# A change to a kernel

A Trainium2 kernel in raw Bass. Each change is traced through the code before it is run; then its result is given, and at the end why.

## The inputs

From the reference program:

~~~python
kernel_name = 'mk_flamingo_gated_d1_seqx_r4_dd8f09'
~~~

The reference program's inputs, by name, type and shape:

~~~text
x: float32 [8, 256, 256]
ctx_1024: float32 [8, 120, 256]
g_xattn: float32 [1]
g_ffn: float32 [1]
L0_xattn_Wq: float32 [256, 16, 16]
L0_xattn_Wk: float32 [256, 4, 16]
L0_xattn_Wv: float32 [256, 4, 16]
L0_xattn_Wo: float32 [16, 256]
L0_ffn_gate_w: float32 [8, 256]
L0_ffn_gate_up_proj: float32 [8, 2048, 256]
L0_ffn_down_proj: float32 [8, 256, 1024]
~~~

## The kernel

This version passes the check below. Parts that the changes do not touch are left out, as marked.

~~~python
from contextlib import ExitStack
import numpy as np
import concourse.bass as bass
from concourse import mybir
F32 = mybir.dt.float32
F32R = mybir.dt.float32r
BF16 = mybir.dt.bfloat16
I32 = mybir.dt.int32
U32 = mybir.dt.uint32
ALU = mybir.AluOpType
ACT = mybir.ActivationFunctionType
AX = mybir.AxisListType
P = 128
B, S, D = 8, 256, 256
A = 120
KVH, GROUPS, HD = 4, 4, 16
E, I = 8, 1024
T = B * S
NT = T // P
TB = S // P
KC = D // P
HR = 2 * HD
EPS = 1e-5
NBLK = (2 * T + E * (P - 1)) // P
NCOL = NBLK + 5
FULL = 2 * T // P
PAIRS = (FULL - 1) // 2
HALF = I // 2
JH = HALF // P
GU = KC * 2 * I
DN = (I // P) * D
RING = 4
CODES = 8 * (E - 2) + 7
PIECE = GU // 2
CHUNK = 512
assert DN == PIECE
CAP = T + P
SLOTS = E * CAP // P
META = E
XW = D + E + 2
RSTD, SHIFT = E, E + 1
KEEP = 16
HO = HD + 1
OW = KVH * HO
SETS = ((0, 1), (2, 3), (4, 5), (6,), (7,))
KEYS = ((0, 1), (1, 4), (4, 8))
SET_OF = {b: g for g, s in enumerate(SETS) for b in s}
ENDS = {s[-1]: g for g, s in enumerate(SETS)}
NS = len(SETS)
OT_AT = TB * OW
RANK_AT = KVH * A
KO = KVH * HD + E
INV_AT = D + E
PICKS = 2 * TB
DEPTH = 4
BY_POOL = 2
WOG_AT = 160
CONSTS = {}
def _const_columns():
    at = 0
    for name, n in (("ident", P), ("kcos", A), ("ksin", A), ("rope", S), ("before", P), ("prio", E),
                    ("base", E), ("limits", E * NT), ("earlier", E * E), ("blocks", NCOL),
                    ("first", E), ("alone", E), ("second", E), ("place", P), ("begin", SLOTS + 1), ("token", NT),
                    ("filler", 1)):
        CONSTS[name] = (at, at + n)
        at += n
    return at
NCONST = _const_columns()
NKV = 2 * KC * P + KC * KVH * HD + KC * E + 2
NWQ = KC * GROUPS * P
def build_program(nc, x_d, xT_d, ctx_d, kvw_d, wq_d, wo_d, woT_d, gu_d, dn_d, const_d, out_d):
    rows_d = nc.dram_tensor("rows_scratch", (T + P, XW), F32, kind="Internal").ap()
    ctx = ExitStack()
    with ctx:
        def sb(name, shape, dt=F32):
            return ctx.enter_context(nc.sbuf_tensor(name, shape, dt))
        def sem(name):
            return ctx.enter_context(nc.semaphore(name))
        x = sb("x", [P, NT, XW])
        xT_all = sb("xT_all", [P, KC, T])
        const = sb("const", [P, NCONST])
# ... lines 82 to 86 left out
        wqc = sb("wqc", [P, KC, P])
        ones = sb("ones", [P, P])
        area = sb("area", [P, KC * B * A])
        ctxT = area[:, :].rearrange("p (k n) -> p k n", k=KC)
        route = sb("route", [P, 4 * A])
        ktmp = route[:, :].rearrange("p (b a) -> p b a", b=4)
        v = sb("v", [A, B, KVH, HO])
        stats = sb("stats", [P, NT, 6])
        stats2 = sb("stats2", [P, NT, 6])
        mv = sb("mv", [P, NT, 2])
        mv2 = sb("mv2", [P, NT, 2])
        rs = sb("rs", [P, NT])
        vareps = sb("vareps", [P, 4, 2 * TB])
        mean_rstd = sb("mean_rstd", [P, 2, 2 * TB])
        expo = sb("expo", [P, 1])
        qrot = sb("qrot", [P, 2, S])
        negmax = sb("negmax", [P, TB, KVH])
        shift = sb("shift", [P, TB, KVH])
        rden = sb("rden", [P, TB, KVH])
        on = sb("on", [P, TB, KVH, HD])
        heads = sb("heads", [P, NWQ])
        raw_wq = heads[:, :].rearrange("p (c g n) -> p c g n", c=KC, g=GROUPS)
        wq = raw_wq[:, :, 0, :]
        probsT = heads[0:A, :].rearrange("a (h s) -> a h s", h=KVH)
        oT = sb("oT", [KO, S])
        tg = sb("tg", [P, 2])
        top = sb("top", [P, NT, E])
        ties = sb("ties", [P, NT, 2, E])
        best = sb("best", [P, 2 * TB, 1])
        pick = route[:, 0:2 * NT * E].rearrange("p (t k e) -> p t k e", k=2, e=E)
        prod, wpart = (route[:, a:a + 4 * TB * E].rearrange("p (t k e) -> p t k e", k=2, e=E)
                       for a in (2 * NT * E, 2 * NT * E + 4 * TB * E))
        gaps = sb("gaps", [P, NT, 2])
        odds = sb("odds", [P, NT, 2])
        den = sb("den", [P, 1])
        weight = sb("weight", [P, 2])
# ... lines 123 to 128 left out
        slot, place = slot_f[:, 0, :, :], slot_f[:, 1, :, :]
# ... lines 130 to 139 left out
        piece_code = sb("piece_code", [P, 2, E])
        tabf = sb("tabf", [P, 4, NCOL])
        tab = sb("tab", [P, 5, NCOL], I32)
        last_block = sb("last_block", [P, 1], I32)
        count_area = area[:, 0:E * NT]
        by_block = area[:, E * NT:E * NT + NCOL * E].rearrange("p (s e) -> p s e", e=E)
        by_base = area[:, E * NT + NCOL * E:E * NT + 2 * NCOL * E].rearrange("p (s e) -> p s e", e=E)
        by_piece = area[:, E * NT + 2 * NCOL * E:E * NT + 4 * NCOL * E].rearrange("p (n s e) -> p n s e", n=2, e=E)
        wraw = sb("wraw", [P, GU + DN])
        gu = sb("gu", [P, 2, 2, GU], F32R)
        dn = sb("dn", [P, 2, 2, DN], F32R)
        early = gu[:, 1, :, :].rearrange("p q n -> p (q n)").bitcast(F32)
        kbd = early[:, 0:B * KVH * A].rearrange("p (b h a) -> p b h a", b=B, h=KVH)
        krot = early[:, B * KVH * A:B * (KVH + 1) * A].rearrange("p (b a) -> p b a", b=B)
        probs = early[:, B * (KVH + 1) * A:(B * (KVH + 1) + 2 * TB * KVH) * A]\
            .rearrange("p (q j h a) -> p q j h a", q=2, j=TB, h=KVH)
        hits = dn[:, 1, :, :].rearrange("p q n -> p (q n)").bitcast(F32)
        at = DEPTH * PICKS * (SLOTS + 1)
        upto = hits[:, 0:at].rearrange("p (q i n) -> p q i n", q=DEPTH, i=PICKS)
        places = [hits[:, at + q * PICKS * P:at + (q + 1) * PICKS * P] for q in range(DEPTH - 1)]
        assert at + (DEPTH - 1) * PICKS * P <= 2 * DN
        at = E * NT + 2 * NCOL * E
        places.append(area[:, at:at + PICKS * P])
        at_place = [ap.rearrange("p (i n) -> p i n", i=PICKS) for ap in places]
        at += 2 * NCOL * E
        from_begin = area[:, at:at + SLOTS + 1]
        assert at + SLOTS + 1 <= KC * B * A and PICKS * P <= 2 * NCOL * E
        late = xT_all[:, :, :].rearrange("p k n -> p (k n)")
        at = 0
        xg = late[:, at:at + 2 * XW].rearrange("p (q n) -> p q n", q=2)
        at += 2 * XW
        meta = late[:, at:at + KEEP * META]
        at += KEEP * META
        xs = late[:, at:at + D]
        at += D
        y = late[:, at:at + RING * D].rearrange("p (r d) -> p r d", r=RING)
        at += RING * D
        silu = late[:, at:at + I].rearrange("p (q n) -> p q n", q=2)
        at += I
        h = late[:, at:at + I].rearrange("p (q n) -> p q n", q=2)
        assert at + I <= KC * T
        xT = sb("xT", [P, 2, 2, KC, P], F32R)
        hT = sb("hT", [P, 2, 2, JH * P], F32R)
        misc = ctx.enter_context(nc.psum_tensor("misc", [P, 512], F32))
        qbank = ctx.enter_context(nc.psum_tensor("qbank", [P, 512], F32))
        sc = ctx.enter_context(nc.psum_tensor("sc", [P, TB, 512], F32))
        pT = ctx.enter_context(nc.psum_tensor("pT", [P, TB, 512], F32))
        att = ctx.enter_context(nc.psum_tensor("att", [P, TB, 512], F32))
        bank = [misc[:, :], qbank[:, :]] + [sc[:, i, :] for i in range(TB)] + [pT[:, i, :] for i in range(TB)] + [att[:, i, :] for i in range(TB)]
        o_ps = misc[:, 0:TB * OW].rearrange("p (j h d) -> p j h d", j=TB, h=KVH)
        oT_ps = misc[0:KO, OT_AT:OT_AT + S]
        def score_ps(j):
            return sc[:, j, 0:KVH * A].rearrange("p (h a) -> p h a", h=KVH)
        inv_ps = att[:, 0, INV_AT:INV_AT + SLOTS + 1]
        rank_ps = sc[:, 0, RANK_AT:RANK_AT + 4 * E].rearrange("p (t e) -> p t e", e=E)
        def c(name, n=P):
            a, b = CONSTS[name]
            return const[0:n, a:b]
        ident = c("ident")
        const_in, masks_in, wkv_in, wq_in, wo_in, woT_in = (
            sem(n) for n in ("const_in", "masks_in", "wkv_in", "wq_in", "wo_in", "woT_in"))
        ctx_in = [sem(f"ctx_in{g}") for g in range(3)]
        xT_in = [sem(f"xT_in{g}") for g in range(4)]
        x_in = [sem(f"x_in{b}") for b in range(B)]
        dve_step, pool_step, fills = sem("dve_step"), sem("pool_step"), sem("fills")
        wq_summed, col_psum, wq_ready, gc_ready, wog_psum, wo_ready, tanh_ready = (
            sem(n) for n in ("wq_summed", "col_psum", "wq_ready", "gc_ready", "wog_psum", "wo_ready", "tanh_ready"))
        k_psum, krot_ready, kbd_ready, v_psum, v_ready = (sem(n) for n in ("k_psum", "krot_ready", "kbd_ready", "v_psum", "v_ready"))
        moments1, moments2, rs_ready, rstd2_ready = (
            sem(n) for n in ("moments1", "moments2", "rs_ready", "rstd2_ready"))
        q_psum, qrot_ready, s_psum, shift_ready, exp_done = (
            sem(n) for n in ("q_psum", "qrot_ready", "s_psum", "shift_ready", "exp_done"))
        pT_psum, pT_copied, o_psum, on_ready, oT_psum, oT_ready, att_psum, top_done, x2_ready = (
            sem(n) for n in ("pT_psum", "pT_copied", "o_psum", "on_ready", "oT_psum", "oT_ready", "att_psum",
# ... lines 214 to 217 left out
        hits_ready, last_hits, upto_ready, inverted, token_at_ready, rows_out, rows_filler, out_init, zero_out = (
            sem(n) for n in ("hits_ready", "last_hits", "upto_ready", "inverted", "token_at_ready", "rows_out", "rows_filler",
                             "out_init", "zero_out"))
# ... lines 221 to 233 left out
        def gu_part(where, part, col, n):
            flat = gu[:, :, :, :].rearrange("p s q n -> p (s q n)")
            return flat[:, bass.ds(where * (2 * GU) + (part * GU + col), n)]
        def dn_part(where, part, col, n):
            flat = dn[:, :, :, :].rearrange("p s q n -> p (s q n)")
            return flat[:, bass.ds(where * (2 * DN) + (part * DN + col), n)]
        def piece_of(where, part, p):
            return gu_part(where, part, p * PIECE, PIECE) if p < 2 else dn_part(where, part, 0, DN)
        def chunk_of(part, p, n):
            if p < 2:
                return gu[:, 0, part, p * PIECE + n * CHUNK:p * PIECE + (n + 1) * CHUNK]
            return dn[:, 0, part, n * CHUNK:(n + 1) * CHUNK]
        def tiles_of(g):
            return TB * SETS[g][0], TB * (SETS[g][-1] + 1)
        x_v = x_d[0:T, :].rearrange("(t p) d -> p t d", p=P)
        SPAN = 2 * S
        EARLY_CONST = CONSTS["before"][0]
        def load_xT(eng, g):
            eng.dma_start(xT_all[:, :, SPAN * g:SPAN * (g + 1)], xT_d[:, :, SPAN * g:SPAN * (g + 1)])\
               .then_inc(xT_in[g], 16)
        def load_x(eng, b):
            eng.dma_start(x[:, TB * b:TB * b + TB, :], x_v[:, TB * b:TB * b + TB, :]).then_inc(x_in[b], 16)
# ... lines 256 to 263 left out
            def load_piece(q):
                e, p = divmod(q, 3)
                if e >= 1:
                    sp.wait_ge(w_lo, q - 2)
                src = gu_d[e][:, p * PIECE:(p + 1) * PIECE] if p < 2 else dn_d[e]
                sp.dma_start(wraw[:, p * PIECE:(p + 1) * PIECE], src).then_inc(w_in[p], 16)
# ... lines 270 to 285 left out
            def store_rows(g):
                a, z = TB * SETS[g][0], TB * (SETS[g][-1] + 1)
                sp.wait_ge(row_ready, g + 1)
                sp.wait_ge(rstd2_ready, z)
                sp.dma_start(rows_v[:, a:z, :], x[:, a:z, :]).then_inc(rows_out, 16)
# ... lines 291 to 306 left out
        def _(pool):
            nc.gpsimd.memset(ones[:, :], 1.0).then_inc(fills, 1)
            nc.gpsimd.memset(ones_bf[:, :], 1.0).then_inc(fills, 1)
            nc.gpsimd.memset(expo[:, :], -0.5).then_inc(fills, 1)
            nc.gpsimd.memset(v[:, :, :, :], 1.0).then_inc(fills, 1)
            nc.gpsimd.memset(kbd[:, 0:4, :, :], 0.0).then_inc(fills, 1)
            nc.gpsimd.memset(kbd[:, 4:8, :, :], 0.0).then_inc(fills, 1)
            pool.sem_inc(y_free, RING)
            pool.wait_ge(fills, 6)
            def split_low(e, p):
                pool.wait_ge(w_hi, 3 * e + (p + 1))
                where = e & 1
                nc.gpsimd.tensor_tensor(piece_of(where, 1, p), wraw[:, p * PIECE:(p + 1) * PIECE],
                                        piece_of(where, 0, p), ALU.subtract).then_inc(w_lo, 1)
            def split_low_first(p):
                pool.wait_ge(w_hi, p + 1)
                for n in range(PIECE // CHUNK):
                    nc.gpsimd.tensor_tensor(chunk_of(1, p, n), wraw[:, p * PIECE + n * CHUNK:p * PIECE + (n + 1) * CHUNK],
                                            chunk_of(0, p, n), ALU.subtract).then_inc(w_lo_first, 1)
            n_step = [0]
            def power(var, b, n, out, sig):
                tmp = vareps[:, n_step[0] % 4, 0:TB * n]
                n_step[0] += 1
                nc.gpsimd.tensor_scalar(tmp, var[:, TB * b:TB * (b + n), 1], EPS, None, ALU.add).then_inc(pool_step, 1)
                pool.wait_ge(pool_step, n_step[0])
                nc.gpsimd.tensor_tensor(out, tmp, expo[:, 0:1].broadcast_to([P, TB * n]), ALU.pow).then_inc(sig, n)
            def score_scale(b, n):
                pool.wait_ge(moments1, TB * (b + n))
                power(mv, b, n, rs[:, TB * b:TB * (b + n)], rs_ready)
            def second_norm(g):
                a, n = SETS[g][0], len(SETS[g])
                pool.wait_ge(moments2, TB * (a + n))
                rstd = x[:, TB * a:TB * (a + n), D + RSTD]
                power(mv2, a, n, rstd, rstd2_ready)
                pool.wait_ge(rstd2_ready, 2 * a + n)
                tmp = mean_rstd[:, g % 2, 0:TB * n]
                n_step[0] += 1
                nc.gpsimd.tensor_tensor(tmp, mv2[:, TB * a:TB * (a + n), 0], rstd, ALU.mult).then_inc(pool_step, 1)
                pool.wait_ge(pool_step, n_step[0])
                nc.gpsimd.tensor_scalar(x[:, TB * a:TB * (a + n), D + SHIFT], tmp, -1.0, None, ALU.mult)\
                  .then_inc(rstd2_ready, n)
            def share_out(g):
                a, z = tiles_of(g)
                n = z - a
                pool.wait_ge(chosen_ready, g + 1)
                pool.wait_ge(odds_ready, g + 1)
                n_step[0] += 1
                nc.gpsimd.tensor_tensor(wpart[:, 0:n, :, :], pick[:, a:z, :, :],
                                        odds[:, a:z, :].rearrange("p t (k o) -> p t k o", o=1).broadcast_to([P, n, 2, E]),
                                        ALU.mult).then_inc(pool_step, 1)
                pool.wait_ge(pool_step, n_step[0])
                nc.gpsimd.tensor_tensor(x[:, a:z, D:D + E], wpart[:, 0:n, 0, :], wpart[:, 0:n, 1, :], ALU.add)\
                  .then_inc(row_ready, 1)
            def place_values(g):
                a, z = tiles_of(g)
                pool.wait_ge(slot_ready, g + 1)
                nc.gpsimd.tensor_tensor(
                    value[:, a:z, :], c("token")[:, a:z].rearrange("p (t o) -> p t o", o=1).broadcast_to([P, z - a, 2]),
                    place[:, a:z, :], ALU.subtract).then_inc(value_ready, 1)
                pool.wait_ge(value_ready, g + 1)
            def mark_places(b, n):
                if b >= DEPTH:
                    pool.wait_ge(inverted, b - DEPTH + 1)
                for i in range(n):
                    t, k = TB * b + i // 2, i % 2
                    ins = nc.gpsimd.tensor_scalar(at_place[b % DEPTH][:, i, :], c("place"), place[:, t, k:k + 1],
                                                  value[:, t, k:k + 1], ALU.is_equal, ALU.mult)
                ins.then_inc(hits_ready, 1)
# ... lines 375 to 397 left out
            def column(s):
                return pool.value_load(tab[0:1, 4, bass.ds(s, 1)], min_val=0, max_val=SLOTS - 1)
            def keep_index(into, s, i):
                nc.gpsimd.tensor_copy(into[:, i:i + 1], token_at[:, bass.ds(column(s), 1)]).then_inc(index_kept, 1)
            def gather(s, q, index):
                if not isinstance(s, int) or s >= 2:
                    pool.wait_ge(x_staged, s - 1)
                    pool.wait_ge(weights_kept, s - 1)
                pool.sem_inc(index_settled, 1)
                nc.gpsimd.indirect_dma_start(out=xg[:, q, :], out_offset=None, in_=rows_d,
                                             in_offset=bass.IndirectOffsetOnAxis(ap=index, axis=0))                  .then_inc(x_loaded[q], 16)
            def scatter(n, r, index):
                pool.wait_ge(y_out, n + 1)
                pool.sem_inc(index_settled, 1)
                nc.gpsimd.indirect_dma_start(
                    out=out_d, out_offset=bass.IndirectOffsetOnAxis(ap=index, axis=0),
                    in_=y[:, r, :], in_offset=None, compute_op=ALU.add).then_inc(y_added, 16)
            def middle_piece(s):
                v = pool.value_load(tab[0:1, 1, bass.ds(s, 1)], min_val=0, max_val=CODES)
                with pool.If(v > 0):
                    split_low((v >> 3) + 1, 1)
            def end_pieces(s):
                v = pool.value_load(tab[0:1, 2, bass.ds(s, 1)], min_val=0, max_val=CODES)
                with pool.If(v > 0):
                    for p in range(3):
                        with pool.If((v & (1 << p)) > 0):
                            split_low((v >> 3) + 1, p)
            def step(s, r):
                middle_piece(s)
                pool.wait_ge(index_kept, s * 2 + 4)
                here, ahead = (r + 1) % RING, (r + 2) % RING
                scatter(s - 1, r, index_out[:, r:r + 1])
                gather(s + 4, here % 2, index_in[:, here:here + 1])
                keep_index(index_out, s, here)
                keep_index(index_in, s + 5, ahead)
                end_pieces(s)
                pool.wait_ge(y_added, 16 * s)
                pool.sem_inc(y_free, 1)
# ... lines 436 to 457 left out
            SURE = (FULL - 1) // RING
# ... lines 459 to 461 left out
            def steps_while_used(s, r, n):
                used = pool.value_load(tab[0:1, 3, bass.ds(s, 1)], min_val=0, max_val=1)
                with pool.If(used > 0):
                    step(s, r)
                    if n > 1:
                        steps_while_used(s + 1, (r + 1) % RING, n - 1)
            ROUNDS = (NBLK - 1) // RING
# ... lines 469 to 478 left out
        def _(act):
            def load_ctx(g):
                a, z = KEYS[g][0] * A, KEYS[g][1] * A
                act.dma_start(ctxT[:, :, a:z], ctx_d[:, :, a:z]).then_inc(ctx_in[g], 16)
# ... lines 483 to 490 left out
            def split_high(e, p):
                act.wait_ge(w_in[p], (e + 1) * 16)
                where = e & 1
                nc.scalar.activation(piece_of(where, 0, p), wraw[:, p * PIECE:(p + 1) * PIECE],
                                     ACT.Copy).then_inc(w_hi, 1)
            def exponentials(b, j):
                act.wait_ge(shift_ready, TB * b + j + 1)
                if b >= 2:
                    act.wait_ge(pT_psum, TB * (b - 2) + j + 1)
                t = TB * b + j
                for hh in range(KVH):
                    ins = nc.scalar.activation(probs[:, b % 2, j, hh, :], score_ps(j)[:, hh, :], ACT.Exp,
                                               bias=shift[:, j, hh:hh + 1], scale=rs[:, t:t + 1])
                ins.then_inc(exp_done, 1)
            def copy_pT(b, j):
                act.wait_ge(pT_psum, TB * b + j + 1)
                if b >= 1:
                    act.wait_ge(o_psum, b)
                nc.scalar.activation(probsT[:, :, P * j:P * (j + 1)], pT[0:A, j, :].rearrange("a (h s) -> a h s", h=KVH),
                                     ACT.Copy).then_inc(pT_copied, 1)
            def copy_v(n, b0, b1, src):
                act.wait_ge(v_psum, n)
                act.wait_ge(fills, 4)
                nc.scalar.activation(v[:, b0:b1, :, 0:HD].rearrange("a b h d -> a (b h) d"),
                                     src.rearrange("a (n d) -> a n d", d=HD), ACT.Copy).then_inc(v_ready, 1)
            def place_keys(g):
                b0, b1 = KEYS[g]
                act.wait_ge(krot_ready, g + 1)
                act.wait_ge(fills, 6)
                for hh in range(KVH):
                    rows = slice(HR * hh, HR * (hh + 1))
                    ins = nc.scalar.activation(kbd[rows, b0:b1, hh, :], krot[rows, b0:b1, :], ACT.Copy)
                ins.then_inc(kbd_ready, 1)
            def copy_oT(b):
                act.wait_ge(oT_psum, b + 1)
                if b >= 1:
                    act.wait_ge(att_psum, b)
                nc.scalar.activation(oT[:, :], oT_ps, ACT.Copy).then_inc(oT_ready, 1)
            def second_odds(g):
                act.wait_ge(gap_ready, g + 1)
                act.wait_ge(rstd2_ready, 2 * SETS[g][0] + len(SETS[g]))
                for t in range(TB * SETS[g][0], TB * (SETS[g][-1] + 1)):
                    ins = nc.scalar.activation(odds[:, t, :], gaps[:, t, :], ACT.Exp, scale=x[:, t, D + RSTD:D + RSTD + 1])
                ins.then_inc(odds_ready, 1)
# ... lines 535 to 541 left out
                    copy_pT(t, 0)
                if t >= 1:
                    copy_oT(t - 1)
                if t - 2 in ENDS:
                    second_odds(ENDS[t - 2])
                if t < B:
                    copy_pT(t, 1)
                if t + 1 < B:
                    exponentials(t + 1, 0)
                    exponentials(t + 1, 1)
                if t == 0:
                    place_keys(2)
                if t < 3:
                    split_high(0, t)
            second_odds(NS - 1)
            def stage(s, q):
                act.wait_ge(x_loaded[q], 16 * ((s >> 1) + 1))
                nc.scalar.activation(xs[:, :], xg[:, q, 0:D], ACT.Identity, scale=xg[:, q, D + RSTD:D + RSTD + 1],
                                     bias=xg[:, q, D + SHIFT:D + SHIFT + 1]).then_inc(x_staged, 1)
                nc.scalar.activation(meta[:, bass.ds((s & (KEEP - 1)) * META, META)], xg[:, q, D:D + META], ACT.Copy)\
                  .then_inc(weights_kept, 1)
            def x_high(s, par):
                act.wait_ge(xT_made, s + 1)
                nc.scalar.activation(xT[:, par, 0, :, :].rearrange("p c t -> p (c t)"), bank[7][:, 0:D],
                                     ACT.Copy).then_inc(xT_hi, 1)
            def gate(s, hf):
                act.wait_ge(gu_made, 2 * s + hf + 1)
                if not isinstance(s, int) or s >= 1:
                    act.wait_ge(h_made, 2 * s + hf - 1)
                nc.scalar.activation(silu[:, hf, :], bank[2 * hf][:, :], ACT.Silu).then_inc(silu_made, 1)
            def h_high(s, hf):
                act.wait_ge(hT_made, 2 * s + hf + 1)
                nc.scalar.activation(hT[:, hf, 0, :], bank[4 + hf][:, :], ACT.Copy).then_inc(hT_hi, 1)
            def middle_piece(s):
                v = act.value_load(tab[0:1, 1, bass.ds(s, 1)], min_val=0, max_val=CODES)
                with act.If(v > 0):
                    split_high((v >> 3) + 1, 1)
            def end_pieces(s):
                v = act.value_load(tab[0:1, 2, bass.ds(s, 1)], min_val=0, max_val=CODES)
                with act.If(v > 0):
                    if not isinstance(s, int) or s >= 1:
                        act.wait_ge(y_made, s)
                    for p in range(3):
                        with act.If((v & (1 << p)) > 0):
                            split_high((v >> 3) + 1, p)
            def step(s, par, first=False):
                gate(s, 0)
                if not first:
                    h_high(s - 1, 1)
                x_high(s + 1, 1 - par)
                stage(s + 2, par)
                if not first:
                    middle_piece(s)
                gate(s, 1)
                h_high(s, 0)
                end_pieces(s)
# ... lines 598 to 605 left out
            def steps_while_used(i, u):
                s = i * 4 + (FULL - 1 + u)
                used = act.value_load(tab[0:1, 3, bass.ds(s, 1)], min_val=0, max_val=1)
                with act.If(used > 0):
                    step(s, (FULL - 1 + u) % 2)
                    if u < 3:
                        steps_while_used(i, u + 1)
# ... lines 613 to 620 left out
        def _(pe):
            wka_v, wkb_v, wv_v, gw_v = (w.rearrange("p (c n) -> p c n", c=KC) for w in (wka, wkb, wv, gw))
            def project_keys(g, to_a, to_b):
                pe.wait_ge(ctx_in[g], 16)
                if g >= 1:
                    pe.wait_ge(krot_ready, g)
                a, z = KEYS[g][0] * A, KEYS[g][1] * A
                for to, w in ((to_a, wka_v), (to_b, wkb_v)):
                    for k in range(KC):
                        mm = nc.tensor.matmul(to[:, 0:z - a], w[:, k, :], ctxT[:, k, a:z],
                                              start=(k == 0), stop=(k == KC - 1))
                mm.then_inc(k_psum, 1)
            def project_values(b0, b1, to):
                for b in range(b0, b1):
                    for k in range(KC):
                        mm = nc.tensor.matmul(to[:, (b - b0) * 64:(b - b0 + 1) * 64], ctxT[:, k, b * A:(b + 1) * A],
                                              wv_v[:, k, :], start=(k == 0), stop=(k == KC - 1))
                mm.then_inc(v_psum, 1)
            def warm_up(n):
                for _ in range(n):
                    nc.tensor.matmul(qbank[:, 0:P], ones[:, :], ones[:, :], start=True, stop=True)
            def stay_warm(n):
                for _ in range(n):
                    nc.tensor.matmul(sc[:, 1, :], ident, const[:, 0:512], start=True, stop=True)
            def project_q(g):
                pe.wait_ge(xT_in[g], 16)
                if g >= 1:
                    pe.wait_ge(qrot_ready, 2 * g)
                for k in range(KC):
                    mm = nc.tensor.matmul(qbank[:, :], wqc[:, k, :], xT_all[:, k, SPAN * g:SPAN * (g + 1)],
                                          start=(k == 0), stop=(k == KC - 1))
                mm.then_inc(q_psum, 1)
            def scores(b, j):
                if j == 0:
                    pe.wait_ge(qrot_ready, b + 1)
                    pe.wait_ge(kbd_ready, 1 if b < KEYS[0][1] else 2 if b < KEYS[1][1] else 3)
                if b >= 1:
                    pe.wait_ge(exp_done, TB * (b - 1) + j + 1)
                nc.tensor.matmul(sc[:, j, 0:KVH * A], qrot[:, b % 2, P * j:P * (j + 1)],
                                 kbd[:, b, :, :].rearrange("p h a -> p (h a)"), start=True, stop=True).then_inc(s_psum, 1)
            def transpose_probs(b, j):
                pe.wait_ge(exp_done, TB * b + j + 1)
                if b >= 1:
                    pe.wait_ge(pT_copied, TB * (b - 1) + j + 1)
                for hh in range(KVH):
                    mm = nc.tensor.transpose(pT[0:A, j, P * hh:P * (hh + 1)], probs[:, b % 2, j, hh, :], ident)
                mm.then_inc(pT_psum, 1)
            def mix_values(b, j):
                if b >= 1:
                    pe.wait_ge(oT_ready, b)
                pe.wait_ge(pT_copied, TB * b + j + 1)
                for hh in range(KVH):
                    mm = nc.tensor.matmul(o_ps[:, j, hh, :], probsT[:, hh, P * j:P * (j + 1)], v[:, b, hh, :],
                                          start=True, stop=True)
                if j == TB - 1:
                    mm.then_inc(o_psum, 1)
            def transpose_o(b):
                pe.wait_ge(on_ready, b + 1)
                for k in range(KC):
                    nc.tensor.matmul(misc[KVH * HD:KO, OT_AT:OT_AT + S], gc[:, k, :], xT_all[:, k, S * b:S * (b + 1)],
                                     start=(k == 0), stop=(k == KC - 1))
                for j in range(TB):
                    mm = nc.tensor.transpose(misc[0:KVH * HD, OT_AT + P * j:OT_AT + P * (j + 1)],
                                             on[:, j, :, :].rearrange("p h d -> p (h d)"), ident)
                mm.then_inc(oT_psum, 1)
            def attend(b, j):
                pe.wait_ge(oT_ready, b + 1)
                if b == 0:
                    pe.wait_ge(krot_ready, 3)
                    pe.wait_ge(wo_ready, 2)
                else:
                    pe.wait_ge(x2_ready, b)
                mm = nc.tensor.matmul(att[:, j, 0:D + E], oT[:, P * j:P * (j + 1)], wo[:, :], start=True, stop=True)
                if j == TB - 1:
                    mm.then_inc(att_psum, 1)
            def ranks(g):
                a, z = TB * SETS[g][0], TB * (SETS[g][-1] + 1)
# ... lines 698 to 713 left out
                nc.tensor.matmul(out, before_bf[:, :], chosen[:, a:a + wide, :].rearrange("p t e -> p (t e)"),
                                 start=False, stop=True).then_inc(rank_psum, 1)
            def invert(b, first, last):
                pe.wait_ge(hits_ready, b + 1)
                if b == B - 1:
                    pe.wait_ge(last_hits, 1)
                pe.wait_ge(upto_ready, b + 1)
                for i in range(PICKS):
                    mm = nc.tensor.matmul(inv_ps, at_place[b % DEPTH][:, i, :], upto[:, b % DEPTH, i, :],
                                          start=(b == first and i == 0), stop=(b == last and i == PICKS - 1))
                mm.then_inc(inverted, 1)
            pe.wait_ge(fills, 4)
            warm_up(12)
# ... lines 727 to 731 left out
            for k in range(KC):
                mm = nc.tensor.matmul(misc[:, 0:P], ones[:, :], wq[:, k, :], start=(k == 0), stop=(k == KC - 1))
            mm.then_inc(col_psum, 1)
            pe.wait_ge(wq_ready, 1)
            project_q(0)
            pe.wait_ge(gc_ready, 1)
            pe.wait_ge(woT_in, 16)
            for k in range(KC):
                mm = nc.tensor.matmul(misc[0:KVH * HD, WOG_AT:WOG_AT + E], woT[:, k, :], gc[:, k, :],
                                      start=(k == 0), stop=(k == KC - 1))
            mm.then_inc(wog_psum, 1)
            scores(0, 0)
            scores(0, 1)
# ... lines 745 to 788 left out
            def transpose_x(s):
                pe.wait_ge(x_staged, s + 1)
                if not isinstance(s, int) or s >= 1:
                    pe.wait_ge(xT_split, s)
                for k in range(KC):
                    mm = nc.tensor.transpose(bank[7][:, k * P:(k + 1) * P], xs[:, k * P:(k + 1) * P], ident)
                mm.then_inc(xT_made, 1)
            def expand(s, par, hf, e):
                if hf == 0:
# ... lines 798 to 802 left out
                for k in range(KC):
                    for xp, wp in ((0, 0), (0, 1), (1, 0)):
                        if hf == 0 and k == 0 and xp == 1:
                            pe.wait_ge(xT_split, s + 1)
                        for n, col in ((0, hf * HALF), (1, I + hf * HALF)):
                            mm = nc.tensor.matmul(bank[2 * hf + n][:, :], xT[:, par, xp, k, :],
                                                  gu_part(where, wp, k * 2 * I + col, HALF),
                                                  start=(k == 0 and xp == 0 and wp == 0), stop=(k == KC - 1 and xp == 1))
                mm.then_inc(gu_made, 1)
            def transpose_h(s, hf):
                pe.wait_ge(h_made, 2 * s + hf + 1)
                if not isinstance(s, int) or s >= 1:
                    pe.wait_ge(hT_split, 2 * s + hf - 1)
                for j in range(JH):
                    mm = nc.tensor.transpose(bank[4 + hf][:, j * P:(j + 1) * P], h[:, hf, j * P:(j + 1) * P], ident)
                mm.then_inc(hT_made, 1)
            def contract(s, hf, e):
                pe.wait_ge(hT_split, 2 * s + hf + 1)
# ... lines 821 to 829 left out
                if hf == 1:
                    mm.then_inc(y_made, 1)
            def expert_of(s):
                return pe.value_load(tab[0:1, 0, bass.ds(s, 1)], min_val=0, max_val=E - 1)
            def step(s, par, first=False):
                e = expert_of(s)
                expand(s, par, 0, e)
                if not first:
                    e_before = expert_of(s - 1)
                    transpose_h(s - 1, 1)
                    contract(s - 1, 0, e_before)
                transpose_x(s + 1)
                expand(s, par, 1, e)
                transpose_h(s, 0)
                if not first:
                    contract(s - 1, 1, e_before)
# ... lines 846 to 853 left out
            def steps_while_used(i, u):
                s = i * 4 + (FULL - 1 + u)
                used = pe.value_load(tab[0:1, 3, bass.ds(s, 1)], min_val=0, max_val=1)
                with pe.If(used > 0):
                    step(s, (FULL - 1 + u) % 2)
                    if u < 3:
                        steps_while_used(i, u + 1)
# ... lines 861 to 868 left out
        def _(dve):
            V = nc.vector
            n_step = [0]
            def link(ins):
                n_step[0] += 1
                ins.then_inc(dve_step, 1)
                dve.wait_ge(dve_step, n_step[0])
            def moments(b, of, into, sig):
                for t in range(TB * b, TB * b + TB):
                    V.bn_stats(of[:, t, :], x[:, t, 0:D]).then_inc(dve_step, 1)
                    n_step[0] += 1
                for t in range(TB * b, TB * b + TB):
                    dve.wait_ge(dve_step, n_step[0] - TB + 1 + t - TB * b)
                    V.bn_aggr(into[:, t, :], of[:, t, :]).then_inc(sig, 1)
            def first_moments(b):
                dve.wait_ge(x_in[b], 16)
                moments(b, stats, mv, moments1)
            def rope_keys(g):
                dve.wait_ge(k_psum, g + 1)
                b0, n = KEYS[g][0], KEYS[g][1] - KEYS[g][0]
                kr, tmp = krot[:, b0:b0 + n, :], ktmp[:, 0:n, :]
                both = lambda name: c(name).rearrange("p (o a) -> p o a", o=1).broadcast_to([P, n, A])
                by_batch = lambda j: att[:, j, 0:n * A].rearrange("p (b a) -> p b a", b=n)
                V.tensor_tensor(kr, by_batch(0), both("kcos"), ALU.mult).then_inc(dve_step, 1)
                V.tensor_tensor(tmp, by_batch(1), both("ksin"), ALU.mult).then_inc(dve_step, 1)
                n_step[0] += 2
                dve.wait_ge(dve_step, n_step[0])
                V.tensor_tensor(kr, kr, tmp, ALU.add).then_inc(krot_ready, 1)
            def rotate_q(b):
                if b % 2 == 0:
                    dve.wait_ge(q_psum, b // 2 + 1)
                if b >= 2:
                    dve.wait_ge(s_psum, TB * (b - 1))
                V.tensor_tensor(qrot[:, b % 2, :], qbank[:, S * (b % 2):S * (b % 2 + 1)], c("rope"), ALU.mult)\
                 .then_inc(qrot_ready, 1)
            def softmax_shift(b):
                dve.wait_ge(s_psum, TB * (b + 1))
                if b >= 1:
                    dve.wait_ge(exp_done, TB * b)
                link(V.tensor_reduce(negmax[:, :, :], sc[:, :, 0:KVH * A].rearrange("p j (h a) -> p j h a", h=KVH),
                                     AX.X, ALU.max, negate=True))
                dve.wait_ge(rs_ready, b + 1)
                V.tensor_tensor(shift[:, :, :], negmax[:, :, :],
                                rs[:, TB * b:TB * (b + 1)].rearrange("p (j o) -> p j o", o=1).broadcast_to([P, TB, KVH]),
                                ALU.mult).then_inc(shift_ready, TB)
            def normalise_o(b):
                dve.wait_ge(o_psum, b + 1)
                if b >= 1:
                    dve.wait_ge(oT_psum, b)
                link(V.reciprocal(rden[:, :, :], o_ps[:, :, :, HD]))
                V.tensor_tensor(on[:, :, :, :], o_ps[:, :, :, 0:HD],
                                rden[:, :, :].rearrange("p j (h o) -> p j h o", o=1).broadcast_to([P, TB, KVH, HD]),
                                ALU.mult).then_inc(on_ready, 1)
            def best_two(b):
                dve.wait_ge(att_psum, b + 1)
                for j in range(TB):
                    V.max(top[:, TB * b + j, :], att[:, j, D:D + E]).then_inc(dve_step, 1)
                    n_step[0] += 1
                dve.wait_ge(dve_step, n_step[0])
                V.tensor_tensor(ties[:, TB * b:TB * (b + 1), :, :],
                                att[:, :, D:D + E].rearrange("p j (k e) -> p j k e", k=1).broadcast_to([P, TB, 2, E]),
                                top[:, TB * b:TB * (b + 1), 0:2].rearrange("p j (k e) -> p j k e", e=1)
                                .broadcast_to([P, TB, 2, E]), ALU.is_equal).then_inc(top_done, 1)
            def choose(g):
                a, z = tiles_of(g)
# ... lines 934 to 938 left out
                def first_of(k):
                    link(V.tensor_reduce(best[:, 0:n, 0], ties[:, a:z, k, :], AX.X, ALU.max))
                    link(V.tensor_tensor(pick[:, a:z, k, :], ties[:, a:z, k, :], best[:, 0:n, :].broadcast_to([P, n, E]),
                                         ALU.is_equal))
# ... lines 943 to 948 left out
            def add_residual(b):
                rows = x[:, TB * b:TB * b + TB, 0:D]
                V.tensor_tensor(rows, att[:, :, 0:D], rows, ALU.add).then_inc(x2_ready, 1)
            def second_moments(b):
                dve.wait_ge(x2_ready, b + 1)
                moments(b, stats2, mv2, moments2)
            def logit_gap(g):
                a, z = tiles_of(g)
                V.tensor_tensor(gaps[:, a:z, :], top[:, a:z, 0:2], top[:, a:z, 0:1].broadcast_to([P, z - a, 2]),
                                ALU.subtract).then_inc(gap_ready, 1)
            def ranks_of_picks(g):
                a, z = tiles_of(g)
                n = z - a
                dve.wait_ge(rank_psum, g + 1)
                link(V.tensor_tensor(prod[:, 0:n, :, :], pick[:, a:z, :, :],
                                     rank_ps[:, 0:n, :].rearrange("p t (o e) -> p t o e", o=1).broadcast_to([P, n, 2, E]),
                                     ALU.mult))
            def slots(g):
                a, z = tiles_of(g)
                n = z - a
                whole = lambda ap, i: ap[:, i, a:z, :].rearrange("p t k -> p (t k)")
                with nc.allow_low_precision(reason="whole numbers below 2 ** 24"):
                    link(V.tensor_reduce(whole(slot_i, 0), prod[:, 0:n, :, :].rearrange("p t k e -> p (t k) e"),
                                         AX.X, ALU.add))
                link(V.tensor_scalar(whole(slot_i, 1), whole(slot_i, 0), P - 1, None, ALU.bitwise_and))
                V.tensor_copy(slot_f[:, :, a:z, :], slot_i[:, :, a:z, :]).then_inc(slot_ready, 1)
            def mark_slots(b):
                dve.wait_ge(slot_ready, SET_OF[b] + 1)
                if b >= DEPTH:
                    dve.wait_ge(inverted, b - DEPTH + 1)
                V.tensor_tensor(upto[:, b % DEPTH, :, :],
                                c("begin").rearrange("p (o n) -> p o n", o=1).broadcast_to([P, PICKS, SLOTS + 1]),
                                slot[:, TB * b:TB * (b + 1), :].rearrange("p t (k o) -> p (t k) o", o=1)
                                .broadcast_to([P, PICKS, SLOTS + 1]), ALU.is_le).then_inc(upto_ready, 1)
            def mark_last_places():
                b = B - 1
                dve.wait_ge(value_ready, NS)
                for i in range(BY_POOL, PICKS):
                    t, k = TB * b + i // 2, i % 2
                    ins = V.tensor_scalar(at_place[b % DEPTH][:, i, :], c("place"), place[:, t, k:k + 1],
                                          value[:, t, k:k + 1], ALU.is_equal, ALU.mult)
                ins.then_inc(last_hits, 1)
            def add_places(g):
                dve.wait_ge(inverted, SETS[g][-1] + 1)
                if g == 0:
                    link(V.tensor_copy(from_begin, inv_ps))
                else:
                    link(V.tensor_tensor(from_begin, inv_ps, from_begin, ALU.add))
            def find_tokens():
                add_places(NS - 1)
                V.scalar_tensor_tensor(out=token_at[:, :], in0=from_begin[:, 0:SLOTS], scalar=c("filler"),
                                       in1=from_begin[:, 1:SLOTS + 1], op0=ALU.add, op1=ALU.subtract).then_inc(token_at_ready, 1)
            def x_low(s, par):
                dve.wait_ge(xT_hi, s + 1)
                V.tensor_tensor(xT[:, par, 1, :, :].rearrange("p c t -> p (c t)"), bank[7][:, 0:D],
                                xT[:, par, 0, :, :].rearrange("p c t -> p (c t)"), ALU.subtract).then_inc(xT_split, 1)
# ... lines 1005 to 1059 left out
                    link(V.tensor_copy(before_bf[:, :], c("before")))
# ... lines 1061 to 1093 left out
            link(V.tensor_tensor(cum, c("earlier").rearrange("p (e n) -> p e n", e=E),
                                 nblk[:, :].rearrange("p (o e) -> p o e", o=1).broadcast_to([P, E, E]), ALU.mult))
# ... lines 1096 to 1117 left out
            link(V.scalar_tensor_tensor(out=piece_code[:, 0, :], in0=nblk[:, :], scalar=1.0, in1=c("alone"),
                                        op0=ALU.is_equal, op1=ALU.mult))
            link(V.tensor_tensor(piece_code[:, 0, :], piece_code[:, 0, :], c("first"), ALU.add))
            link(V.tensor_copy(piece_code[:, 1, :], c("second")))
# ... lines 1122 to 1129 left out
            def product(s, hf):
                dve.wait_ge(silu_made, 2 * s + hf + 1)
                if not isinstance(s, int) or s >= 1:
                    dve.wait_ge(hT_made, 2 * s + hf - 1)
                V.tensor_tensor(h[:, hf, :], silu[:, hf, :], bank[2 * hf + 1][:, :], ALU.mult).then_inc(h_made, 1)
            def h_low(s, hf):
                dve.wait_ge(hT_hi, 2 * s + hf + 1)
                V.tensor_tensor(hT[:, hf, 1, :], bank[4 + hf][:, :], hT[:, hf, 0, :], ALU.subtract)\
                 .then_inc(hT_split, 1)
            def weigh(s, last=False):
# ... lines 1140 to 1156 left out
                V.tensor_scalar(out, bank[6][:, 0:D], scale, None, ALU.mult).then_inc(y_out, 1)
            def step(s, par, first=False):
                product(s, 0)
                if not first:
                    h_low(s - 1, 1)
                x_low(s + 1, 1 - par)
                product(s, 1)
                h_low(s, 0)
                if not first:
                    weigh(s - 1)
# ... lines 1167 to 1170 left out
            def steps_while_used(i, u):
                s = i * 4 + (FULL - 1 + u)
                used = dve.value_load(tab[0:1, 3, bass.ds(s, 1)], min_val=0, max_val=1)
                with dve.If(used > 0):
                    step(s, (FULL - 1 + u) % 2)
                    if u < 3:
                        steps_while_used(i, u + 1)
# ... lines 1178 to 1182 left out
def shape_constants():
    out = np.zeros((P, NCONST), np.float32)
    def put(name, value):
        a, b = CONSTS[name]
        out[:, a:b] = value
    inv = (np.float32(1.0) / np.float32(10000.0) ** (np.arange(0, HD, 2, dtype=np.float32) / np.float32(HD)))
    ang = np.arange(S, dtype=np.float32)[:, None] * inv[None, :].astype(np.float32)
    cos, sin = np.cos(ang).astype(np.float32), np.sin(ang).astype(np.float32)
    row = np.arange(P) % HR
    d = row % HD
    sign = np.where(d % 2 == 0, -1.0, 1.0).astype(np.float32)[:, None]
    put("ident", np.eye(P))
    put("rope", np.where((row < HD)[:, None], cos[:, d // 2].T, sign * sin[:, d // 2].T) / np.float32(HD ** 0.5))
    put("kcos", cos[:A, d // 2].T)
    put("ksin", sign * sin[:A, d // 2].T)
    put("before", np.arange(P)[:, None] < np.arange(P)[None, :])
    put("prio", E - np.arange(E)[None, :])
    put("base", np.arange(E)[None, :] * (CAP // P))
    steps = np.where(np.arange(NT) == 0, -1, P * np.arange(NT))
    put("limits", (np.arange(E)[:, None] * CAP + steps[None, :]).reshape(1, -1))
    put("earlier", (np.arange(E)[None, :] < np.arange(E)[:, None]).reshape(1, E * E))
    put("blocks", np.arange(NCOL)[None, :])
    put("place", np.arange(P)[None, :])
    put("begin", P * np.arange(SLOTS + 1)[None, :])
    put("token", P * np.arange(NT)[None, :] + np.arange(P)[:, None] - T)
    put("filler", T + np.arange(P)[:, None])
    e = np.arange(E)
    leads = e <= E - 2
    put("first", np.where(leads, 8 * e + 1, 0)[None, :])
    put("alone", np.where(leads, 6, 0)[None, :])
    put("second", np.where(leads, 8 * e + 4, 0)[None, :])
    return out
def kernel(**inputs):
    import concourse.bacc as bacc
    from concourse.bass_utils import run_bass_kernel_spmd
    x = np.ascontiguousarray(inputs["x"]).reshape(T, D)
    ctx = np.ascontiguousarray(inputs["ctx_1024"])
    Wq, Wk, Wv, Wo = (np.ascontiguousarray(inputs[f"L0_xattn_{n}"]) for n in ("Wq", "Wk", "Wv", "Wo"))
    gate = np.ascontiguousarray(inputs["L0_ffn_gate_w"])
    gup = np.ascontiguousarray(inputs["L0_ffn_gate_up_proj"])
    down = np.ascontiguousarray(inputs["L0_ffn_down_proj"])
    g2 = np.concatenate([np.ascontiguousarray(inputs["g_xattn"]), np.ascontiguousarray(inputs["g_ffn"])])
    swap = np.arange(HD) ^ 1
    def by_chunk(a):
        return a.reshape(KC, P, -1).transpose(1, 0, 2).reshape(P, -1)
# ... lines 1228 to 1233 left out
    rows = np.zeros((T + P, XW), np.float32)
    rows[:T, :D] = x
    rows[T:, D] = 1
    arrays = {
# ... lines 1238 to 1242 left out
        "wo": np.block([[np.tile(Wo, (KVH, 1)), np.zeros((KVH * HD, E), np.float32)],
                        [np.zeros((E, D), np.float32), np.eye(E, dtype=np.float32)]]),
        "woT": by_chunk(np.tile(Wo.T, (1, KVH))).reshape(P, KC, KVH * HD),
# ... lines 1246 to 1251 left out
    aps = [nc.dram_tensor(f"in_{k}", a.shape, mybir.dt.from_np(a.dtype), kind="ExternalInput").ap() for k, a in arrays.items()]
    out = nc.dram_tensor("out", (T + P, D), F32, kind="ExternalOutput").ap()
# ... lines 1254 to 1257 left out
~~~

## The check

Each version is built for the chip and then run in the instruction-level simulator with its race detector on. The run must end, and the outputs must be finite and agree with the reference within bounds. A version can fail by a data race, a semaphore race, a deadlock, NaN or inf, wrong values, a read of memory that it has not written, or a refusal by the build. The simulator fills memory that was never written with NaN and refuses most reads of bytes that still belong to an earlier tile.

## Change 1, to the kernel above

~~~diff
--- before.py
+++ after.py
@@ -656,8 +656,11 @@
                     pe.wait_ge(kbd_ready, 1 if b < KEYS[0][1] else 2 if b < KEYS[1][1] else 3)
                 if b >= 1:
                     pe.wait_ge(exp_done, TB * (b - 1) + j + 1)
-                nc.tensor.matmul(sc[:, j, 0:KVH * A], qrot[:, b % 2, P * j:P * (j + 1)],
-                                 kbd[:, b, :, :].rearrange("p h a -> p (h a)"), start=True, stop=True).then_inc(s_psum, 1)
+                for hp in range(2):
+                    rows = slice(64 * hp, 64 * hp + 64)
+                    mm = nc.tensor.matmul(sc[:, j, 2 * A * hp:2 * A * (hp + 1)], qrot[rows, b % 2, P * j:P * (j + 1)],
+                                 kbd[rows, b, 2 * hp:2 * hp + 2, :].rearrange("p h a -> p (h a)"), start=True, stop=True)
+                mm.then_inc(s_psum, 1)
             def transpose_probs(b, j):
                 pe.wait_ge(exp_done, TB * b + j + 1)
                 if b >= 1:
@@ -670,6 +673,7 @@
                     pe.wait_ge(oT_ready, b)
                 pe.wait_ge(pT_copied, TB * b + j + 1)
                 for hh in range(KVH):
+                    if b == 5: nc.tensor.matmul(misc[32 * hh:32 * hh + 17, 384:512], v[:, b, hh, :], probsT[:, hh, P * j:P * (j + 1)], start=True, stop=True)
                     mm = nc.tensor.matmul(o_ps[:, j, hh, :], probsT[:, hh, P * j:P * (j + 1)], v[:, b, hh, :],
                                           start=True, stop=True)
                 if j == TB - 1:
~~~

### Trace

1. Hunk by hunk.
   - `scores`: one matmul with K=128 and 480 columns becomes two with K=64 and 240 columns each. Operands are `qrot` and `kbd` on partitions 0-63 and then 64-127. The output stays in bank `sc[:, j]`. `s_psum` still rises by one, now on the second matmul.
   - `mix_values`: at b=5, one matmul is added per head, from `v` and `probsT` into `misc[32*hh:32*hh+17, 384:512]`. No semaphore is added.

2. Does the split keep the arithmetic? `place_keys` fills `rows = slice(HR * hh, HR * (hh + 1))` with HR=32. Heads 0 and 1 are therefore on rows 0-63, and heads 2 and 3 on rows 64-127. The two pool memsets zero the other blocks. For hp=0 the columns are 0:240 and the heads 0:2. For hp=1 they are 240:480 and 2:4. Only products with zero are dropped, so the values stay the same for b=0, b=4 and b=7.

3. Does the second `start=True` hurt the first half? The Trainium skill's PSUM page says that it clears bits over the bank but not data. Neither half accumulates further, so columns 0:240 survive.

4. Is `s_psum` still a sound completion signal? Each call gives one increment: 2 after b=0, 12 after b=5, 16 after b=7. `softmax_shift` waits on `TB * (b + 1)`, the same totals. The TensorE page states that matmuls complete in program order, so the increment on the second one covers the first.

5. Are the two halves ordered in their PSUM writes? For hp=0 the operands start at partition 0 with 64 rows; for hp=1 they start at 64. These are disjoint row groups, hence different row tiles. Each output has M=128 and covers all four quadrants of one bank, `sc[:, 0]` or `sc[:, 1]`. No wait stands between the two calls in `for hp in range(2)`.
   The TensorE page describes tiles on different row groups running concurrently, with starts a few ns apart. Completion in order does not stop their write streams from overlapping. The PSUM page of the Trainium skill says that different row tiles may not access one bank at the same time, that software must keep them apart, and that such a pair raised a collision at 4 or more fp32 columns. Here there are 240 columns each, and disjoint columns do not help because the conflict is by bank and quadrant. The first trip, `scores(0, 0)`, already has this pair, and so has every later one.

6. Are reads of `sc` still guarded? At b=5, j=1 the wait is `exp_done >= 9`... the value is TB*4+1+1 = 10. That covers the exponentials of b=4, j=1, which follow `shift_ready` and thus the DVE reduction. Both halves come after this wait. The cross-engine side closes.

7. Is the added matmul in `mix_values` legal? `v[:, 5, hh, :]` is [120, 17] and `probsT[:, hh, ...]` is [120, 128], so the output is [17, 128]. Start partitions are 0, 32, 64 and 96, each with 17 rows inside its own 32-partition column tile. Columns 384:512 end exactly at the bank's 512 fp32. Source rows start at 0, so all four and the following `o_ps` matmul share the row start.

8. Does the write overlap live data in `misc`? OW=4*17=68, so `o_ps` takes columns 0:136 and OT_AT=136. `oT_ps` is `misc[0:72, 136:392]`. Columns 384:392 therefore overlap on some partitions. Before the write comes `pe.wait_ge(oT_ready, b)`, here 5, meaning `copy_oT(4)` has finished reading. For batch 5, `transpose_o` waits `on_ready >= 6`, which follows `o_psum` from `mix_values(5, 1)`. It then rewrites partitions 0-63 and 64-71 over columns 136:392, after the added writes in TensorE order. The overlap closes.

9. Can another engine touch bank `misc` meanwhile? `normalise_o(4)` finished before `on_ready` 5, hence before `oT_psum` 5 and `oT_ready` 5. `normalise_o(5)` waits `o_psum >= 6`, raised by the last j=1 matmul. The zero region also breaks no open group: each `o_ps` matmul is a complete group.

10. Who writes the added operands? `probsT` is covered by `pe.wait_ge(pT_copied, TB * b + j + 1)`. `v[:, 5]` is the same slice that the neighbouring matmul reads for hh. The wait on `v_ready` is in left-out lines; any wait placed before `mix_values(5, 0)` covers both.

11. Weighing: hunk two closes on `oT_ready` and on the rewrite in `transpose_o`. Hunk one keeps values and counts, but puts two row tiles into one bank and the same quadrants with nothing between them, from the first batch on. Whether a detector reports a TensorE pair is the remaining doubt. The forecast is a PSUM bank conflict in `scores(0, 0)`.

Verdict before the run: it fails with a data race (chance of passing: 36 in 100).

### Result

The version failed with a data race.

~~~text
PsumBankConflict: PSUM bank conflict (core 0): PE WRITE(sc) and the earlier PE WRITE(sc) both use PSUM bank 2, partitions 0-31, and nothing orders them: the earlier instruction is PE instruction #25 and engine PE is only synchronized with PE instructions through #22. PSUM collision: two Tensor Engine matmuls from different row tiles (stationary operands at SBUF partitions 0 and 64, tiling mode 64x128) write the same PSUM bank quadrant (partitions 0-127 and 0-127) without ordering. The PE array runs different row tiles of one tiling mode concurrently; on trn2 this is NRT error 1004 (PSUM_COLLISION) at 4 or more fp32 columns per matmul and silently wrong sums at 1-2 columns.
Prior Instruction I-4382 :  PE Matmult wait:S[kbd_ready]>=1 out=[dt.float32@sc_set:[[1024, 128], [1, 240]]] in=[dt.float32@gu_set+8192:[[16384, 64], [1, 240]], dt.float32@qrot_set:[[512, 64], [1, 128]]] start_tensor_calc=True stop_tensor_calc=True tile_size=(64, 128) tile_position=(0, 0) 
Current Instruction I-4383 :  PE Matmult out=[dt.float32@sc_set+240:[[1024, 128], [1, 240]]] in=[dt.float32@gu_set+1057008:[[16384, 64], [1, 240]], dt.float32@qrot_set+32768:[[512, 64], [1, 128]]] start_tensor_calc=True stop_tensor_calc=True tile_size=(64, 128) tile_position=(64, 0)  update:S[s_psum]++1
~~~

## Trying a fix

Step 5 found it: PE instruction #25, the `hp` 0 matmul of `scores(0, 0)`, and its `hp` 1 partner use stationary partitions 0 and 64 and write bank 2. PE is synchronized only through #22, so a completion wait must stand between the halves.

~~~diff
--- before.py
+++ after.py
@@ -203,4 +203,5 @@
         x_in = [sem(f"x_in{b}") for b in range(B)]
         dve_step, pool_step, fills = sem("dve_step"), sem("pool_step"), sem("fills")
+        s_half = sem("s_half")
         wq_summed, col_psum, wq_ready, gc_ready, wog_psum, wo_ready, tanh_ready = (
             sem(n) for n in ("wq_summed", "col_psum", "wq_ready", "gc_ready", "wog_psum", "wo_ready", "tanh_ready"))
@@ -661,4 +662,7 @@
                     mm = nc.tensor.matmul(sc[:, j, 2 * A * hp:2 * A * (hp + 1)], qrot[rows, b % 2, P * j:P * (j + 1)],
                                  kbd[rows, b, 2 * hp:2 * hp + 2, :].rearrange("p h a -> p (h a)"), start=True, stop=True)
+                    if hp == 0:
+                        mm.then_inc(s_half, 1)
+                        pe.wait_ge(s_half, TB * b + j + 1)
                 mm.then_inc(s_psum, 1)
             def transpose_probs(b, j):
~~~

Each first half raises `s_half` once, and PE waits for 1, 2, up to 16 before the second half, so the two row tiles no longer overlap. `s_psum` keeps its totals. The next first half in that bank already waits on `exp_done`. The new counts assume calls in (b, j) order, which is likely, since some calls are left out. The added `misc` matmuls at b=5 share one row start and were not reached before; they remain the smaller risk. Chance of passing: 87 in 100.

The patched version passed the check.

The pass confirms that waiting on `s_half` between the halves removes the conflict; the patched version was not run on a chip. The patch cures the fault and keeps both parts of the change. It gives up the overlap of the two row tiles within each call. That calls come in (b, j) order was a guess at left-out lines. The `misc` matmuls at b=5 ran only together with the repair, so no run tested them alone.

## Why change 1 failed

The deciding rule, from the Trainium skill's PSUM page, is that different row tiles of one tiling mode may not write one bank and quadrant at the same time, and software must keep them apart. Before the change, each call of `scores` wrote its 480 columns of the `sc` bank with one matmul over all 128 rows, so it had no second row tile.

A chip would be harmed too: the PSUM page gives error 1004 at 4 or more fp32 columns per matmul, and each half has 240. This kernel was not run on a chip.

The trace in hindsight. The forecast was right. Step 5 decided it, and the message settles the doubt of step 11, whether the detector reports a pair of TensorE writes.

Steps 4 to 6 hold on a recount: `s_psum` reaches 2, 12 and 16, and the `exp_done` wait at b=5, j=1 is 10. The additions in `mix_values` were cleared in steps 7 to 10. The failing run stopped before b=5 and did not test them; the patched version keeps them and passed. Step 10 rested on a left-out `v_ready` wait.

To carry over. When two matmuls use different row tiles, as after a split along the contraction rows, check whether they write the same PSUM bank and quadrants without ordering; disjoint columns and in-order completion do not separate them.
